# Quantized transformer block: patch tokens, causal attention, gated feed-forward, on five engines

A Trainium2 kernel in raw Bass, and a series of changes to it. Each change is traced through the code, then its result is given.

The kernel turns image patches into normalised tokens, joins them with text tokens, and runs attention over 68 tokens per batch entry, then a gated feed-forward layer. Each engine has its own instruction stream, and named semaphores order all sharing of the SBUF `arena` and of the eight PSUM banks. Attention runs as 4 turns of 16 units: PE computes scores, DVE takes negated row maxima, Pool splits them into three bf16 parts and stages values in `vst`, ACT takes exponentials and copies results out. `step` pipelines these stages on PE with lags of 0, 1, 3 and 4 units. After each turn the row sums are moved by DMA and inverted on DVE; Pool multiplies them into the results of the first three turns, and ACT biases the results.

## The inputs

The reference program's inputs, by name, type and shape:

~~~text
x: float32 [32, 3, 96, 96]
txt: float32 [32, 32, 256]
L0_tok_g1: float32 [768]
L0_tok_b1: float32 [768]
L0_tok_W_mlp: float32 [768, 256]
L0_tok_b_mlp: float32 [256]
L0_tok_g2: float32 [256]
L0_tok_b2: float32 [256]
L0_attn_Wqkv: float32 [768, 256]
L0_attn_bqkv: float32 [768]
L0_attn_Wproj: float32 [256, 256]
L0_attn_bproj: float32 [256]
L0_ffn_w_gate: float32 [768, 256]
L0_ffn_w_up: float32 [768, 256]
L0_ffn_w_down: float32 [256, 768]
~~~

## The kernel

This version passes the check below. Parts that the changes do not touch are left out, as marked.

~~~python
from contextlib import ExitStack
import concourse.bass as bass
from concourse import mybir
from concourse.bass_isa import ReduceOp
P = 128
B, CH, IMG = 32, 3, 96
PS = 16
GRID = IMG // PS
N_IMG, N_TXT = GRID * GRID, 32
T = N_IMG + N_TXT
TOK = B * T
NT = TOK // P
D = 256
DC = D // P
PD = PS * PS * CH
KC = PD // P
HEADS, HD = 16, 16
HID = 768
MC = HID // P
LEN_Q = CH * PS * IMG
HALF_B = B // 2
TP = HALF_B * GRID
BG = 4
NBG = B // BG
GT = BG * T
PAIRS = 2 * BG
UNITS = 16
TURNS = HEADS // 4
MROW = 96
MPARTS = 3
KROWS = MROW + MPARTS * PAIRS
MRING = 4
MAGIC = 12582912.0
MAGIC16 = MAGIC / 65536.0
NEG = -1e30
LN_EPS, TOK_EPS = 1e-5, -1e-5
f32, bf16, f16 = mybir.dt.float32, mybir.dt.bfloat16, mybir.dt.float16
ALU, ACT, AX = mybir.AluOpType, mybir.ActivationFunctionType, mybir.AxisListType
class Chain:
    def __init__(self, eng, sem):
        self.eng, self.sem, self.n, self.more = eng, sem, 0, 0
    def __call__(self, ins):
        self.n += 1
        ins.then_inc(self.sem, 1)
        self.eng.wait_ge(self.sem, self.n + self.more)
    def enter(self, turn, per_turn):
        self.start, self.more = self.n, (turn - 1) * per_turn
    def leave(self, turns, per_turn):
        assert self.n - self.start == per_turn, (self.n - self.start, per_turn)
        self.n, self.more = self.start + turns * per_turn, 0
def program(nc, x, txt, g1, b1, W_mlp, b_mlp, g2, b2, Wqkv, bqkv, Wproj, bproj, w_gate, w_up, w_down,
            scratch, out):
    ctx = ExitStack()
    with ctx:
        def sb(name, shape, dt=f32):
            return ctx.enter_context(nc.sbuf_tensor(name, shape, dt))
        sems = {}
        def sem(name):
            if name not in sems:
                sems[name] = ctx.enter_context(nc.semaphore(name))
            return sems[name]
        h = sb("h", [P, NT, D])
        ffn_w = sb("ffn_w", [P, 3, 1536])
        wqkvT = sb("wqkvT", [P, DC, 3 * D], bf16)
        wprojT = sb("wprojT", [P, TURNS, D], bf16)
        ident = sb("ident", [P, P])
        ident16 = sb("ident16", [P, P], bf16)
        bproj_b = sb("bproj_b", [P, D])
        pick = sb("pick", [KROWS, T], bf16)
        zero = sb("zero", [T, 1])
        negm = sb("negm", [T, 2, PAIRS])
        negm_r = sb("negm_r", [T, 2, PAIRS])
        negm_p = sb("negm_p", [T, 2, MPARTS * PAIRS], bf16)
        qk_bias = sb("qk_bias", [P, 4])
        v_bias = sb("v_bias", [P, TURNS])
        v_sel = sb("v_sel", [P, 4])
        v_rows = sb("v_rows", [P, 1])
        sc = sb("sc", [P, 64])
        st = sb("st", [P, NT * 6])
        mv = sb("mv", [P, NT, 2])
        rs = sb("rs", [P, 5, NT])
        mxs = sb("mxs", [P, 64])
        g1c = sb("g1c", [P, KC])
        b1c = sb("b1c", [P, KC])
        wsc = sb("wsc", [P, 3, 2, 48])
        arena = sb("arena", [P, 39936])
        def at(byte, cols, dt=f32, rows=P):
            size = {f32: 4, bf16: 2, f16: 2}[dt]
            assert byte % 4 == 0 and byte + cols * size <= 39936 * 4
            v = arena[0:rows, byte // 4:(byte + cols * size) // 4]
            return v if dt == f32 else v.bitcast(dt)
        xt = [at(18432 * t, 4608, rows=TP).rearrange("p (s w q) -> p s w q", s=48, w=GRID) for t in (0, 1)]
        xn = [at(36864 + 18432 * t, 4608, rows=TP).rearrange("p (w f) -> p w f", w=GRID) for t in (0, 1)]
        xT = [at(73728 + 2304 * k, KC * TP).rearrange("p (k t) -> p k t", k=KC) for k in (0, 1)]
        w_tok = at(78336, KC * D).rearrange("p (k d) -> p k d", k=KC)
        w_tokg = at(84480, KC * D).rearrange("p (k d) -> p k d", k=KC)
        b1_e = at(90624, KC * TP).rearrange("p (k t) -> p k t", k=KC)
        y = [at(92928 + 6144 * t, GRID * D, rows=TP).rearrange("p (w d) -> p w d", w=GRID) for t in (0, 1)]
        g2_b, b2_b, bmlp_b, bias_b = (at(105216 + 1024 * k, D, rows=TP) for k in range(4))
        qkv_raw = at(109312, 1536)
# ... lines 101 to 107 left out
        qk = [[at(36864 + 8704 * (2 * a + b), 2 * TOK, f16).rearrange("p (m n) -> p m n", m=2)
               for b in (0, 1)] for a in (0, 1)]
        vals = at(71680, B * D, rows=T).rearrange("p (b f) -> p b f", b=B)
        qb = [at(104448 + 8704 * s, 2 * TOK, f16).rearrange("p (j n) -> p j n", j=2) for s in (0, 1)]
        ks = [at(121856 + 4352 * s, TOK, f16) for s in (0, 1)]
        pt = [at(130560 + 2176 * s, PAIRS * T, rows=T) for s in (0, 1)]
        vst = at(149760, 512, rows=T).rearrange("p (s n) -> p s n", s=2)
        mask_q = at(151808, GT, bf16, rows=T)
        mask_k = at(152352, MRING * PAIRS * T, bf16, rows=KROWS).rearrange(
            "p (r n) -> p r n", r=MRING)
        own = at(156704, PAIRS * T, bf16)
# ... lines 119 to 130 left out
        ps = ctx.enter_context(nc.psum_tensor("ps", [P, 8, 512], f32))
        def ps16(bank):
            return ps[:, bank, :].bitcast(bf16)
# ... lines 134 to 138 left out
        C = {n: sc[:, k:k + 1] for k, n in enumerate(names)}
# ... lines 140 to 142 left out
        QUADS = [(0, 4), (4, 8), (8, 12), (12, 16), (16, 17)]
        TWOS = [(t, min(t + 2, NT)) for t in range(0, NT, 2)]
        def ring(k):
            return k % MRING
        def shift_sums(sp, i):
            sp.wait_ge(sem("o_out"), UNITS * (i + 1))
            if i:
                sp.wait_ge(sem("o_scaled"), i)
            for g in range(4):
                sp.dma_start(sums[32 * g:32 * g + 16, :],
                             ot[32 * g + 16:32 * g + 32, TOK * i:TOK * (i + 1)]).then_inc(
                    sem("sums_in"), 16)
        def x8_out(dve, V, n):
            a, b = QUADS[n]
            dve.wait_ge(sem("x8_T"), n + 1)
            V.tensor_copy(x8T[:, :, P * a:P * b],
                          ps16(n % 2)[:, 0:2 * P * (b - a)].rearrange("p (c n) -> p c n", c=DC)).then_inc(
                sem("x8T"), 1)
# ... lines 161 to 163 left out
            def load_x(t):
                for r in range(GRID):
                    sp.dma_start(
                        arena[HALF_B * r:HALF_B * (r + 1), 4608 * t:4608 * (t + 1)].rearrange(
                            "p (c f) -> p c f", c=CH),
                        x[HALF_B * t:HALF_B * (t + 1), :, PS * r:PS * (r + 1), :].rearrange(
                            "b c r w -> b c (r w)")).then_inc(sem(f"x_in{t}"), 16)
# ... lines 171 to 195 left out
            def fill(hp):
                s, m, row = hp % 2, hp // 4, 32 * (hp % 4)
                for c in range(4):
                    sp.dma_start(ks[s][32 * c:32 * c + 32, :], qk[1][c % 2][row:row + 32, m, :]).then_inc(
                        sem(f"qk_filled{s}"), 16)
                    for j in (0, 1):
                        sp.dma_start(qb[s][32 * c + 16 * j:32 * c + 16 * j + 16, j, :],
                                     qk[0][c // 2][row + 16 * j:row + 16 * j + 16, m, :]).then_inc(
                            sem(f"qk_filled{s}"), 16)
# ... lines 205 to 226 left out
        def _(pool):
            chain = Chain(pool, sem("pool_chain"))
            def spread(v, rows):
                return v.rearrange("(a n) -> a n", a=1).broadcast_to([rows, v.shape[0]])
            for dst, src in ((g1c[:, :], g1), (b1c[:, :], b1)):
                v = src.rearrange("(a p c) -> c p a", a=2, c=CH)
# ... lines 233 to 237 left out
            pool.dma_start(qk_bias[:, :], bqkv[0:2 * D].rearrange("(m p) -> p m", p=P),
                           allow_slow_non_contiguous=True).then_inc(
                sem("bias_in"), 16)
            chain(pool.memset(v_bias[:, :], 0.0))
            for g in range(4):
                pool.dma_start(v_bias[32 * g:32 * g + 16, :],
                               bqkv[2 * D:3 * D].rearrange("(i g p) -> g p i", g=4, p=HD)[g],
                               allow_slow_non_contiguous=True).then_inc(
                    sem("bias_in"), 16)
            chain(pool.memset(ident[:, :], 0.0))
            chain(pool.affine_select(out=ident[:, :], in_=ident[:, :], compare_op=ALU.not_equal, fill=1.0,
                                     base=0, pattern=[[-1, P]], channel_multiplier=1))
            pool.tensor_copy(ident16[:, :], ident[:, :]).then_inc(sem("ident"), 1)
            pool.memset(C["magic"], MAGIC).then_inc(sem("consts"), 1)
            chain(pool.memset(zero[:, :], 0.0))
            pool.memset(C["nmagic"], -MAGIC).then_inc(sem("consts"), 1)
            chain(pool.memset(v_sel[:, :], 1.0))
            chain(pool.affine_select(out=v_sel[:, :], in_=v_sel[:, :], compare_op=ALU.is_ge, fill=0.0, base=0,
                                     pattern=[[-32, 4]], channel_multiplier=1))
            chain(pool.affine_select(out=v_sel[:, :], in_=v_sel[:, :], compare_op=ALU.is_ge, fill=0.0,
                                     base=HD - 1, pattern=[[32, 4]], channel_multiplier=-1))
            chain(pool.memset(mask_q[:, :], 0.0))
            chain(pool.affine_select(out=mask_q[:, :], in_=mask_q[:, :], compare_op=ALU.is_ge, fill=NEG,
                                     base=0, pattern=[[0, BG], [-1, T]], channel_multiplier=1))
            chain(pool.memset(mask_k[:, :, :], 0.0))
            chain(pool.affine_select(out=mask_k[0:T, :, :], in_=mask_k[0:T, :, :], compare_op=ALU.is_ge,
                                     fill=NEG, base=0, pattern=[[0, MRING * PAIRS], [1, T]],
                                     channel_multiplier=-1))
            chain(pool.memset(pick[:, :], 0.0))
            chain(pool.affine_select(out=pick[:, :], in_=pick[:, :], compare_op=ALU.not_equal, fill=1.0,
                                     base=0, pattern=[[-1, T]], channel_multiplier=1))
            chain(pool.memset(pick[MROW:KROWS, :], 1.0))
            chain(pool.memset(own[:, :], 0.0))
            for part in range(MPARTS):
                chain(pool.affine_select(out=own[:, :], in_=own[:, :], compare_op=ALU.not_equal, fill=1.0,
                                         base=-MROW - PAIRS * part, pattern=[[-1, PAIRS], [0, T]],
                                         channel_multiplier=1))
            pool.memset(vst[:, :, :], 1.0).then_inc(sem("masks"), 1)
            for n, (key, raw) in enumerate((("qkv", qkv_raw), ("proj", proj_raw))):
                pool.wait_ge(sem("w_max"), n + 1)
                pool.partition_all_reduce(C[f"am{n}"], C[f"am{n}"], P, ReduceOp.absmax).then_inc(
                    sem("w_allmax"), 1)
                pool.wait_ge(sem("w_scale"), n + 1)
                chain(pool.tensor_scalar(raw, raw, C["i" + key], MAGIC, ALU.mult, ALU.add))
                if n == 0:
                    pool.tensor_scalar(qkv_int, raw.rearrange("p (r f) -> p r f", r=6), 1.0, -MAGIC,
                                       ALU.mult, ALU.add).then_inc(sem("w_int"), 1)
                else:
                    chain(pool.memset(proj_int, 0.0))
                    for r in range(2):
                        pool.tensor_scalar(proj_int[:, r, :, 0:HD],
                                           raw[:, D * r:D * (r + 1)].rearrange("p (h e) -> p h e", e=HD),
                                           1.0, -MAGIC, ALU.mult, ALU.add).then_inc(sem("w_int"), 1)
            def ffn_weight(k):
                w = ffn_w[:, k, :].rearrange("p (b e) -> p b e", e=32)
                t = wtmp.rearrange("p (b e) -> p b e", e=32)
                pool.wait_ge(sem("blk_scale"), k + 1)
                chain(pool.tensor_tensor(t, w, wsc[:, k, 1, :].unsqueeze(2).broadcast_to([P, 48, 32]), ALU.mult))
                chain(pool.tensor_scalar(wtmp, wtmp, 1.0, MAGIC, ALU.mult, ALU.add))
                chain(pool.tensor_scalar(wtmp, wtmp, 1.0, -MAGIC, ALU.mult, ALU.add))
                pool.tensor_tensor(w, t, wsc[:, k, 0, :].unsqueeze(2).broadcast_to([P, 48, 32]), ALU.mult).then_inc(
                    sem("ffn_w"), 1)
                pool.wait_ge(sem("ffn_w"), k + 1)
            def all_max(key, ready, n):
                pool.wait_ge(sem(ready), n)
                pool.partition_all_reduce(C[key], C[key], P, ReduceOp.absmax).then_inc(
                    sem(f"{key}_all"), 1)
            all_max("bmx", "bias_max", 1)
            ffn_weight(0)
            ffn_weight(1)
            all_max("am2", "x1_max", 1)
            pool.wait_ge(sem("w_T"), 2)
            for s in (0, 1):
                pool.memset(qb[s], 0.0).then_inc(sem("qb_zeroed"), 1)
            for n in range(8):
                m, half = n // 2, n % 2
                which, tile = m % 2, m // 2
                pool.wait_ge(sem("qk_f32"), n + 1)
                pool.tensor_scalar(qk[which][0][:, tile, 1088 * half:1088 * (half + 1)], qk32[n % 2],
                                   1.0, 0.0, ALU.mult, ALU.add).then_inc(sem("qk_high"), 1)
            pool.memset(sums, 1.0).then_inc(sem("sums_set"), 1)
            def stage_values(i, k):
                s, bg, j0 = k % 2, k % 8, 32 * (k // 8)
                if not (isinstance(i, int) and i == 0 and k < 2):
                    pool.wait_ge(sem("pv_done"), UNITS * i + k - 1)
                pool.wait_ge(sem("vals"), B // 2)
                pool.tensor_copy(
                    vst[:, s, :].rearrange("p (b j e) -> p b j e", b=BG, j=2)[:, :, :, 0:HD],
                    vals[:, BG * bg:BG * (bg + 1), :].rearrange("p b (t f) -> p b t f", t=TURNS)[
                        :, :, bass.ds(i, 1), j0:j0 + 32].rearrange("p b t (j e) -> p b (t j) e", j=2)
                ).then_inc(sem("vst_ready"), 1)
            def split_maxima(i, k):
                s = k % 2
                pool.wait_ge(sem("negm"), UNITS * i + k + 1)
                if not (isinstance(i, int) and i == 0 and k < 2):
                    pool.wait_ge(sem("mt_done"), UNITS * i + k - 1)
                n0, r, p = negm[:, s, :], negm_r[:, s, :], negm_p[:, s, :]
                zeros = zero[:, :].broadcast_to([T, PAIRS])
                chain(pool.tensor_tensor(p[:, 0:8], n0, zeros, ALU.add))
                chain(pool.tensor_tensor(r[:, 0:8], n0, p[:, 0:8], ALU.subtract))
                chain(pool.tensor_tensor(p[:, 8:16], r[:, 0:8], zeros, ALU.add))
                pool.tensor_tensor(p[:, 16:24], r[:, 0:8], p[:, 8:16], ALU.subtract).then_inc(
                    sem("negm_parts"), 1)
            def scale_o(i):
                pool.wait_ge(sem("sums_inv"), i)
                pool.wait_ge(sem("sums_in"), 64)
                pool.tensor_tensor(ot[:, bass.ds((i - 1) * TOK, TOK)], ot[:, bass.ds((i - 1) * TOK, TOK)],
                                   sums, ALU.mult).then_inc(sem("o_scaled"), 1)
            for k in range(UNITS):
                split_maxima(0, k)
                if k >= 2:
                    stage_values(0, k - 2)
            with pool.Fori(1, TURNS) as i:
                chain.enter(i, 3 * UNITS)
                for k in range(UNITS):
                    split_maxima(i, k)
                    stage_values(i - 1 if k < 2 else i, (k - 2) % UNITS)
                    if k == 8:
                        scale_o(i)
                chain.leave(TURNS - 1, 3 * UNITS)
            for k in (UNITS - 2, UNITS - 1):
                stage_values(TURNS - 1, k)
            ffn_weight(2)
            all_max("am3", "o_max", TURNS)
            all_max("am4", "x2_max", 1)
            all_max("am5", "gate_max", 1)
            for n in range(NBG):
                pool.wait_ge(sem("gate_y"), n + 1)
                g = gate[:, :, GT * n:GT * (n + 1)]
                pool.tensor_scalar(g, g, 1.0, -MAGIC, ALU.mult, ALU.add).then_inc(sem("gate_int"), 1)
            all_max("am6", "h_max", 1)
            all_max("amu", "u_max", 1)
            pool.wait_ge(sem("rh"), 1)
            for n in range(NBG):
                g = gate[:, :, GT * n:GT * (n + 1)]
                pool.tensor_scalar(g, g, C["rh"], MAGIC, ALU.mult, ALU.add).then_inc(sem("hid_y"), 1)
            all_max("am7", "p_max", 1)
        @block.scalar
        def _(act):
            chain = Chain(act, sem("act_chain"))
            def root(n, rows, a, b):
                act.wait_ge(sem("var"), n)
                act.activation(rs[0:rows, 1, a:b], rs[0:rows, 0, a:b], ACT.Sqrt).then_inc(sem("root"), 1)
            act.wait_ge(sem("consts"), 2)
            def norm(g):
                t, w = tok_groups[g]
                act.activation(xn[t][:, w, :].rearrange("p (s q) -> p s q", q=PS), xt[t][:, :, w, :],
                               ACT.Identity, bias=rs[0:TP, 4, w + GRID * t:w + GRID * t + 1],
                               scale=rs[0:TP, 3, w + GRID * t:w + GRID * t + 1]).then_inc(sem("xn"), 1)
            root(1, TP, 0, GRID)
            act.wait_ge(sem("rstd"), 1)
            norm(0)
            for g in range(12):
                if g == 3:
                    root(2, TP, GRID, 2 * GRID)
                if g + 1 == GRID:
                    act.wait_ge(sem("rstd"), 2)
                if g + 1 < 12:
                    norm(g + 1)
                act.wait_ge(sem("xn_T"), g + 1)
                if g >= 2:
                    act.wait_ge(sem("tok_mm"), g - 1)
                b0 = 2 * (g % 2)
                act.activation(xT[g % 2].rearrange("p (a k) t -> p a (k t)", a=2),
                               ps[:, b0:b0 + 2, 0:3 * TP], ACT.Copy).then_inc(sem("xT"), 1)
                if g == 7:
                    root(3, TP, 0, GRID)
            root(4, TP, GRID, 2 * GRID)
            act.wait_ge(sem("w_T"), 1)
            act.activation(wqkvT[:, 0, :], ps16(0)[:, 0:3 * D], ACT.Copy).then_inc(sem("wqkvT"), 1)
# ... lines 408 to 418 left out
            act.wait_ge(sem("ix"), 1)
            for a, b in QUADS:
                act.activation(x1[:, a:b, :], x1[:, a:b, :], ACT.Identity, bias=C["magic"],
                               scale=C["ix"]).then_inc(sem("x1_y"), 1)
            act.wait_ge(sem("qk_scale"), 1)
            for n in range(8):
# ... lines 425 to 430 left out
                act.activation(qk32[n % 2].rearrange("p (a n) -> p a n", a=4),
                               ps[:, 4 * (n % 2):4 * (n % 2) + 4, 0:GT], ACT.Identity,
                               bias=qk_bias[:, 2 * which + tile:2 * which + tile + 1],
                               scale=C["sk" if which else "sq"]).then_inc(sem("qk_f32"), 1)
            for n in range(B // 2):
                act.wait_ge(sem("v_mm"), n + 1)
                act.activation(vals[:, 2 * n:2 * n + 2, :],
                               ps[0:T, n % 8, :].rearrange("p (b f) -> p b f", b=2),
                               ACT.Copy).then_inc(sem("vals"), 1)
            def exps(i, k):
                s = k % 2
                act.wait_ge(sem("st_done"), UNITS * i + k + 1)
                if not (isinstance(i, int) and i == 0 and k < 2):
                    act.wait_ge(sem("pv_done"), UNITS * i + k - 1)
                act.activation(pt[s].rearrange("p (a n) -> p a n", a=2), ps[0:T, 4:6, 0:GT], ACT.Exp,
                               scale=C["if2"][0:T]).then_inc(sem("probs"), 1)
            def out_o(i, k):
                r = 64 * (k // 8)
                act.wait_ge(sem("pv_done"), UNITS * i + k + 1)
                act.wait_ge(sem("v_mm"), B // 2)
                act.activation(ot[r:r + 64, bass.ds(TOK * i + GT * (k % 8), GT)], ps[r:r + 64, 6, 0:GT],
                               ACT.Copy).then_inc(sem("o_out"), 1)
            def bias_o(i, a=0, b=TOK):
                act.wait_ge(sem("o_scaled"), i)
                act.wait_ge(sem("bias_in"), 80)
                act.activation(ot[:, bass.ds((i - 1) * TOK + a, b - a)],
                               ot[:, bass.ds((i - 1) * TOK + a, b - a)], ACT.Identity,
                               bias=v_bias[:, bass.ds(i - 1, 1)], scale=C["sv"]).then_inc(sem("o_biased"), 1)
            act.wait_ge(sem("bias_in"), 80)
            for k in range(UNITS):
                exps(0, k)
                if k:
                    out_o(0, k - 1)
            with act.Fori(1, TURNS) as i:
                for k in range(UNITS):
                    exps(i, k)
                    out_o(i - 1 if k == 0 else i, (k - 1) % UNITS)
                    if k == 13:
                        bias_o(i)
            out_o(TURNS - 1, UNITS - 1)
            bias_o(TURNS)
            act.wait_ge(sem("io"), 1)
            for n, (a, b) in enumerate(QUADS):
                o = ot.rearrange("p (i n) -> p i n", i=TURNS)[:, :, P * a:P * b]
                act.activation(o, o, ACT.Identity, bias=C["magic"], scale=C["io"]).then_inc(sem("o_y"), 1)
# ... lines 476 to 482 left out
                for t in range(a, b):
                    act.activation(x2[:, t, :], h[:, t, :], ACT.Identity, bias=rs[:, 4, t:t + 1],
                                   scale=rs[:, 3, t:t + 1]).then_inc(sem("x2"), 1)
            act.wait_ge(sem("ix2"), 1)
            for n, (a, b) in enumerate(TWOS):
                act.activation(x2[:, a:b, :], x2[:, a:b, :], ACT.Identity, bias=C["magic"],
                               scale=C["ix2"]).then_inc(sem("x2_y"), 1)
            def out_ffn(which, dst, n, m, first):
                act.wait_ge(sem(f"{which}_mm"), 3 * n + m + 1)
                act.wait_ge(sem("o8"), len(QUADS))
                act.activation(dst[:, 2 * m:2 * m + 2, bass.ds(GT * n, GT)], ps[:, 2 * m:2 * m + 2, 0:GT],
                               ACT.Copy).then_inc(sem(f"{which}_out"), 1)
            def gate_y(n):
                g = gate[:, :, bass.ds(GT * n, GT)]
                act.activation(g, g, ACT.Identity, bias=C["magic"], scale=C["rg"]).then_inc(sem("gate_y"), 1)
            def sigmoid(n):
                act.wait_ge(sem("gate_int"), n + 1)
                if n >= 2:
                    act.wait_ge(sem("hid"), n - 1)
                act.activation(sig[n % 2], gate[:, :, GT * n:GT * (n + 1)], ACT.Sigmoid,
                               scale=C["sg"]).then_inc(sem("sigm"), 1)
# ... lines 504 to 527 left out
        def _(dve):
            chain = Chain(dve, sem("dve_chain"))
            V = nc.vector
            def rstd(n, rows, a, b, eps):
                r = [rs[0:rows, k, a:b] for k in range(5)]
                V.tensor_scalar(r[0], mv[0:rows, a:b, 1], 1.0, eps, ALU.mult, ALU.add).then_inc(sem("var"), 1)
                dve.wait_ge(sem("root"), n)
                chain(V.reciprocal(r[2], r[1]))
                chain(V.tensor_tensor(r[1], r[2], r[2], ALU.mult))
                chain(V.tensor_tensor(r[1], r[1], r[0], ALU.mult))
                chain(V.tensor_scalar(r[1], r[1], -0.5, 1.5, ALU.mult, ALU.add))
                chain(V.tensor_tensor(r[3], r[2], r[1], ALU.mult))
                V.scalar_tensor_tensor(r[4], mv[0:rows, a:b, 0], -1.0, r[3], ALU.mult, ALU.mult).then_inc(
                    sem("rstd"), 1)
            def scale(mx, s, inv, qmax, least):
                chain(V.tensor_scalar(C[s], C[mx], 1.0 / qmax, least, ALU.mult, ALU.max))
                ins = V.reciprocal(C[inv], C[s])
                return ins
            dve.wait_ge(sem("param_in"), 16 * 10)
            V.tensor_copy(b1_e, b1c[:, :].unsqueeze(2).broadcast_to([P, KC, TP])).then_inc(sem("b1_e"), 1)
            def x_stats(t):
                dve.wait_ge(sem(f"x_in{t}"), 96)
                for w in range(GRID):
                    for a in (0, 1):
                        chain(V.bn_stats(st[0:TP, 12 * w + 6 * a:12 * w + 6 * a + 6],
                                         xt[t][:, 24 * a:24 * (a + 1), w, :]))
                    chain(V.bn_aggr(mv[0:TP, GRID * t + w, :], st[0:TP, 12 * w:12 * w + 12]))
                rstd(t + 1, TP, GRID * t, GRID * (t + 1), TOK_EPS)
            x_stats(0)
            dve.wait_ge(sem("wtok_in"), 48)
            V.tensor_tensor(w_tokg, w_tok, g1c[:, :].unsqueeze(2).broadcast_to([P, KC, D]), ALU.mult).then_inc(
                sem("wtok_g"), 1)
            x_stats(1)
            dve.wait_ge(sem("bias_mm"), 1)
            chain(V.tensor_tensor(bias_b, ps[0:TP, 6, 0:D], bmlp_b, ALU.add))
            for n, (name, raw, key) in enumerate((("wqkv_in", qkv_raw, "qkv"), ("wproj_in", proj_raw, "proj"))):
                dve.wait_ge(sem(name), 16)
                V.tensor_reduce(C[f"am{n}"], raw, axis=AX.X, op=ALU.max, apply_absolute_value=True).then_inc(
                    sem("w_max"), 1)
            dve.wait_ge(sem("bias_in"), 80)
            V.tensor_reduce(C["bmx"], qk_bias[:, :], axis=AX.X, op=ALU.max, apply_absolute_value=True).then_inc(
                sem("bias_max"), 1)
            for n, key in enumerate(("qkv", "proj")):
                dve.wait_ge(sem("w_allmax"), n + 1)
                scale(f"am{n}", "s" + key, "i" + key, 127.0, 1e-8).then_inc(sem("w_scale"), 1)
            for k in range(3):
                dve.wait_ge(sem(f"ffn_in{k}"), 16)
# ... lines 575 to 579 left out
            def y_group(g):
                t, w = tok_groups[g]
                dve.wait_ge(sem("tok_mm"), g + 1)
                yy = y[t][:, w, :]
                ins = V.tensor_tensor(yy, ps[0:TP, 4 + g % 2, 0:D], bias_b, ALU.add)
                ins.then_inc(sem("y_out"), 1)
                dve.wait_ge(sem("y_out"), g + 1)
                chain(V.bn_stats(st[0:TP, 0:6], yy))
                chain(V.bn_aggr(mv[0:TP, GRID * t + w, :], st[0:TP, 0:6]))
            def y_norm(t):
                rstd(3 + t, TP, GRID * t, GRID * (t + 1), TOK_EPS)
                dve.wait_ge(sem("rstd"), 3 + t)
                for w in range(GRID):
                    c = GRID * t + w
                    chain(V.tensor_scalar(y[t][:, w, :], y[t][:, w, :], rs[0:TP, 3, c:c + 1],
                                          rs[0:TP, 4, c:c + 1], ALU.mult, ALU.add))
                chain(V.tensor_tensor(y[t], y[t], g2_b.unsqueeze(1).broadcast_to([TP, GRID, D]), ALU.mult))
                V.tensor_tensor(y[t], y[t], b2_b.unsqueeze(1).broadcast_to([TP, GRID, D]), ALU.add).then_inc(
                    sem("tok_out"), 1)
            for g in range(12):
# ... lines 600 to 603 left out
            def layer_norm(n, first, a, b, name, dst, col):
                for t in range(a, b):
                    chain(V.bn_stats(st[:, 6 * t:6 * t + 6], h[:, t, :]))
                    chain(V.bn_aggr(mv[:, t, :], st[:, 6 * t:6 * t + 6]))
                rstd(first + n, P, a, b, LN_EPS)
                dve.wait_ge(sem(name), b)
                chain(V.tensor_reduce(mxs[:, col:col + 1], dst[:, a:b, :], axis=AX.XY, op=ALU.max,
                                      apply_absolute_value=True))
            for n, (a, b) in enumerate(LN1):
                dve.wait_ge(sem(f"h_in{n}"), 16)
                layer_norm(n, 5, a, b, "x1", x1, n)
            V.tensor_reduce(C["am2"], mxs[:, 0:2], axis=AX.X, op=ALU.max).then_inc(sem("x1_max"), 1)
            dve.wait_ge(sem("am2_all"), 1)
            scale("am2", "sx", "ix", 127.0, 1e-8).then_inc(sem("ix"), 1)
# ... lines 618 to 630 left out
            dve.wait_ge(sem("masks"), 1)
            chain(V.tensor_reduce(v_rows[:, :], v_sel[:, :], axis=AX.X, op=ALU.add))
            V.tensor_tensor(C["sv"], C["t0"], v_rows[:, :], ALU.mult).then_inc(sem("qk_scale"), 1)
            for n, (a, b) in enumerate(QUADS):
                dve.wait_ge(sem("x1_y"), n + 1)
                V.tensor_scalar(x8[:, a:b, :], x1[:, a:b, :], -MAGIC, None, ALU.add).then_inc(sem("x8"), 1)
                if n:
                    x8_out(dve, V, n - 1)
            x8_out(dve, V, len(QUADS) - 1)
            for n in range(8):
                m, half = n // 2, n % 2
# ... lines 642 to 644 left out
                V.tensor_tensor(qk[which][1][:, tile, cols], qk32[n % 2], qk[which][0][:, tile, cols],
                                ALU.subtract).then_inc(sem("qk_low"), 1)
            for a, b in QUADS:
                chain(V.tensor_tensor(h[:, a:b, :], h[:, a:b, :],
                                      bproj_b[:, :].unsqueeze(1).broadcast_to([P, b - a, D]), ALU.add))
            def row_max(i, k):
                b0 = 2 * (k % 2)
                dve.wait_ge(sem("s_done"), UNITS * i + k + 1)
                if not (isinstance(i, int) and i == 0 and k < 2):
                    dve.wait_ge(sem("negm_parts"), UNITS * i + k - 1)
                V.tensor_reduce(negm[:, k % 2, :].rearrange("p (a r) -> p a r", a=2),
                                ps[0:T, b0:b0 + 2, 0:GT].rearrange("p a (r k) -> p a r k", k=T),
                                axis=AX.X, op=ALU.max, negate=True).then_inc(sem("negm"), 1)
            def place(i, k):
                dve.wait_ge(sem("mt_done"), UNITS * i + k + 1)
                if not (isinstance(i, int) and i == 0 and k < MRING):
                    dve.wait_ge(sem("st_done"), UNITS * i + k + 1 - MRING)
                r = ring(k)
                V.tensor_tensor(
                    mask_k[MROW:KROWS, r, :].rearrange("p (r q) -> p r q", q=T),
                    ps16(7)[MROW:KROWS, 0:T].unsqueeze(1).broadcast_to([MPARTS * PAIRS, PAIRS, T]),
                    own[MROW:KROWS, :].rearrange("p (r q) -> p r q", q=T), ALU.mult).then_inc(sem("rows"), 1)
            def sums_inv(i):
                dve.wait_ge(sem("sums_in"), 64 * i)
                V.reciprocal(sums, sums).then_inc(sem("sums_inv"), 1)
            def o_max(i):
                dve.wait_ge(sem("o_biased"), i)
                dve.wait_ge(sem("x1_max"), 1)
                V.tensor_reduce(mxs[:, bass.ds(i - 1, 1)], ot[:, bass.ds((i - 1) * TOK, TOK)], axis=AX.X,
                                op=ALU.max, apply_absolute_value=True).then_inc(sem("o_max"), 1)
            for k in range(UNITS):
                row_max(0, k)
                if k:
                    place(0, k - 1)
            with dve.Fori(1, TURNS) as i:
                for k in range(UNITS):
                    row_max(i, k)
                    place(i - 1 if k == 0 else i, (k - 1) % UNITS)
                    if k == 6:
                        sums_inv(i)
                    if k == 15:
                        o_max(i)
            place(TURNS - 1, UNITS - 1)
            dve.wait_ge(sem("sums_in"), 64 * TURNS)
            last = ot[:, (TURNS - 1) * TOK:TURNS * TOK]
            V.reciprocal(sums, sums).then_inc(sem("sums_inv"), 1)
# ... lines 691 to 701 left out
            otv = ot.rearrange("p (i n) -> p i n", i=TURNS)
            for n, (a, b) in enumerate(QUADS):
                dve.wait_ge(sem("o_y"), n + 1)
                V.tensor_scalar(o8[:, :, P * a:P * b], otv[:, :, P * a:P * b], -MAGIC, None, ALU.add).then_inc(
                    sem("o8"), 1)
            for n, (a, b) in enumerate(LN2):
                for t in range(a, b):
                    dve.wait_ge(sem("proj_mm"), t + 1)
                    V.scalar_tensor_tensor(h[:, t, :], ps[:, t % 4, 0:D], C["sop"], h[:, t, :], ALU.mult,
                                           ALU.add).then_inc(sem("h2"), 1)
                dve.wait_ge(sem("h2"), b)
                layer_norm(n, 7, a, b, "x2", x2, n)
            V.tensor_reduce(C["am4"], mxs[:, 0:len(LN2)], axis=AX.X, op=ALU.max).then_inc(sem("x2_max"), 1)
            dve.wait_ge(sem("am4_all"), 1)
            scale("am4", "sx2", "ix2", 32767.0, 1e-12).then_inc(sem("ix2"), 1)
            for n, (a, b) in enumerate(TWOS):
                dve.wait_ge(sem("x2_T"), n + 1)
                V.tensor_scalar(x2T[:, :, P * a:P * b],
                                ps[:, n % 4, 0:2 * P * (b - a)].rearrange("p (c n) -> p c n", c=DC),
                                -MAGIC, None, ALU.add).then_inc(sem("x2T"), 1)
            def part_max(which, src, n, m):
                dve.wait_ge(sem(f"{which}_out"), 3 * n + m + 1)
                dve.wait_ge(sem("x2_max"), 1)
                V.tensor_reduce(mxs[:, bass.ds(3 * n + m, 1)], src[:, 2 * m:2 * m + 2, bass.ds(GT * n, GT)],
                                axis=AX.XY, op=ALU.max, apply_absolute_value=True).then_inc(
                    sem(f"{which}_pmax"), 1)
            with dve.Fori(0, NBG) as n:
                for m in range(3):
                    part_max("gate", gate, n, m)
            dve.wait_ge(sem("gate_pmax"), 24)
            V.tensor_reduce(C["am5"], mxs[:, 0:24], axis=AX.X, op=ALU.max).then_inc(sem("gate_max"), 1)
            dve.wait_ge(sem("am5_all"), 1)
            def rescale(mx, unit_scale, s, r):
                chain(V.tensor_scalar(C["t0"], C[mx], unit_scale, 1.0 / 32767.0, ALU.mult, ALU.mult))
                chain(V.tensor_scalar(C[s], C["t0"], 1e-12, None, ALU.max))
                chain(V.reciprocal(C["t1"], C[s]))
                return V.tensor_tensor(C[r], C["t1"], unit_scale, ALU.mult)
            rescale("am5", C["sx2"], "sg", "rg").then_inc(sem("rg"), 1)
            def hidden(n):
                s, g = sig[n % 2], gate[:, :, GT * n:GT * (n + 1)]
                dve.wait_ge(sem("sigm"), n + 1)
                chain(V.tensor_scalar(s, s, 65535.0 / 65536.0, MAGIC16, ALU.min, ALU.add))
                chain(V.tensor_scalar(s, s, -MAGIC16, None, ALU.add))
                V.tensor_tensor(g, s, g, ALU.mult).then_inc(sem("hid"), 1)
                dve.wait_ge(sem("hid"), n + 1)
                chain(V.tensor_reduce(mxs[:, 32 + n:33 + n], g, axis=AX.XY, op=ALU.max,
                                      apply_absolute_value=True))
# ... lines 749 to 774 left out
            def prod_y(t):
                u = up[:, :, P * t:P * (t + 1)]
                V.tensor_scalar(u, u, C["ro"], MAGIC, ALU.mult, ALU.add).then_inc(sem("prod_y"), 1)
            def final(t):
                dve.wait_ge(sem("down_mm"), t + 1)
                V.scalar_tensor_tensor(h[:, t, :], ps[:, t % 4, 0:D], C["soo"], h[:, t, :], ALU.mult,
                                       ALU.add).then_inc(sem("final"), 1)
            for t in range(NT):
                prod_y(t)
# ... lines 784 to 788 left out
        def _(pe):
            mm, tr = nc.tensor.matmul, nc.tensor.transpose
            pe.wait_ge(sem("ident"), 1)
            def tok_T(g):
                t, w = tok_groups[g]
                pe.wait_ge(sem("xn"), g + 1)
                if g >= 2:
                    pe.wait_ge(sem("xT"), g - 1)
                for k in range(KC):
                    ins = tr(ps[:, 2 * (g % 2) + k // 3, TP * (k % 3):TP * (k % 3 + 1)],
                             xn[t][:, w, P * k:P * (k + 1)], ident[0:TP, 0:TP])
                ins.then_inc(sem("xn_T"), 1)
# ... lines 801 to 829 left out
            for n, (a, b) in enumerate(QUADS):
# ... lines 831 to 837 left out
                ins.then_inc(sem("x8_T"), 1)
            pe.wait_ge(sem("x8T"), len(QUADS))
            pe.wait_ge(sem("wprojT"), 1)
            for n in range(8):
# ... lines 842 to 852 left out
            for n in range(B // 2):
# ... lines 854 to 856 left out
                else:
                    pe.wait_ge(sem("vals"), n - 7)
                for b in range(2):
                    for c in range(DC):
                        ins = mm(ps[0:T, n % 8, D * b:D * (b + 1)], x8T[:, c, T * (2 * n + b):T * (2 * n + b + 1)],
                                 wqkvT[:, c, 2 * D:3 * D], start=c == 0, stop=c == DC - 1)
                ins.then_inc(sem("v_mm"), 1)
            pe.wait_ge(sem("vals"), B // 2)
            pe.wait_ge(sem("masks"), 1)
            def scores(i, k):
# ... lines 867 to 878 left out
            def maxima(i, k):
                pe.wait_ge(sem("negm_parts"), UNITS * i + k + 1)
                if not (isinstance(i, int) and i == 0 and k < 1):
                    pe.wait_ge(sem("rows"), UNITS * i + k)
                tr(ps16(7)[MROW:KROWS, 0:T], negm_p[:, k % 2, :], ident16[0:T, 0:T]).then_inc(
                    sem("mt_done"), 1)
# ... lines 885 to 910 left out
            def step(i, k, until=UNITS):
                for f, lag in ((scores, 0), (maxima, 1), (scores_T, 3), (values, 4)):
                    if lag <= k and k - lag < until:
                        f(i, k - lag)
                    elif k < lag and not isinstance(i, int):
                        f(i - 1, k - lag + UNITS)
# ... lines 917 to 938 left out
            for n, (a, b) in enumerate(QUADS):
                pe.wait_ge(sem("o8"), n + 1)
                for t in range(a, b):
                    if t >= 4:
# ... lines 943 to 948 left out
            for n, (a, b) in enumerate(TWOS):
# ... lines 950 to 956 left out
                ins.then_inc(sem("x2_T"), 1)
            pe.wait_ge(sem("x2T"), len(TWOS))
            pe.wait_ge(sem("ffnwT"), 9)
            def hidden_mm(which, w, n, first):
                for m in range(3):
                    if not first:
                        pe.wait_ge(sem(f"{which}_out"), 3 * n + m - 2)
                    for a in (0, 1):
                        for c in range(DC):
                            ins = mm(ps[:, 2 * m + a, 0:GT], w[:, c, P * (2 * m + a):P * (2 * m + a + 1)],
                                     x2T[:, c, bass.ds(GT * n, GT)], start=c == 0, stop=c == DC - 1)
                    ins.then_inc(sem(f"{which}_mm"), 1)
# ... lines 969 to 984 left out
_INS = ['x', 'txt', 'L0_tok_g1', 'L0_tok_b1', 'L0_tok_W_mlp', 'L0_tok_b_mlp', 'L0_tok_g2', 'L0_tok_b2',
        'L0_attn_Wqkv', 'L0_attn_bqkv', 'L0_attn_Wproj', 'L0_attn_bproj', 'L0_ffn_w_gate', 'L0_ffn_w_up',
        'L0_ffn_w_down']
def kernel(**inputs):
# ... lines 989 to 994 left out
    for name in _INS:
        a = _np.ascontiguousarray(inputs[name])
        arrays[f"in_{name}"] = a
        args.append(nc.dram_tensor(f"in_{name}", a.shape, _mybir.dt.from_np(a.dtype), kind="ExternalInput").ap())
    args.append(nc.dram_tensor("token_scratch", (B, T, D), _mybir.dt.float32).ap())
    args.append(nc.dram_tensor("out_0", (B, T, D), _mybir.dt.float32, kind="ExternalOutput").ap())
# ... lines 1001 to 1004 left out
~~~

## The check

Each version is built for the chip and then run in the instruction-level simulator with its race detector on. The run must end, and the outputs must be finite and agree with the reference within bounds. A version can fail by a data race (a PSUM bank conflict among them), a semaphore race, a deadlock, NaN or inf, wrong values, a read of memory that it has not written, or a refusal by the build. The simulator fills memory that was never written with NaN and refuses most reads of bytes that still belong to an earlier tile.

## Change 1, to the kernel above

This one passes the check and is taken as given; a later change starts from it.

~~~diff
--- before.py
+++ after.py
@@ -1,7 +1,6 @@
 from contextlib import ExitStack
 import concourse.bass as bass
 from concourse import mybir
-from concourse.bass_isa import ReduceOp
 P = 128
 B, CH, IMG = 32, 3, 96
 PS = 16
@@ -275,7 +274,7 @@
             pool.memset(vst[:, :, :], 1.0).then_inc(sem("masks"), 1)
             for n, (key, raw) in enumerate((("qkv", qkv_raw), ("proj", proj_raw))):
                 pool.wait_ge(sem("w_max"), n + 1)
-                pool.partition_all_reduce(C[f"am{n}"], C[f"am{n}"], P, ReduceOp.absmax).then_inc(
+                pool.partition_all_reduce(C[f"am{n}"], C[f"am{n}"], P, bass.bass_isa.ReduceOp.absmax).then_inc(
                     sem("w_allmax"), 1)
                 pool.wait_ge(sem("w_scale"), n + 1)
                 chain(pool.tensor_scalar(raw, raw, C["i" + key], MAGIC, ALU.mult, ALU.add))
@@ -300,7 +299,7 @@
                 pool.wait_ge(sem("ffn_w"), k + 1)
             def all_max(key, ready, n):
                 pool.wait_ge(sem(ready), n)
-                pool.partition_all_reduce(C[key], C[key], P, ReduceOp.absmax).then_inc(
+                pool.partition_all_reduce(C[key], C[key], P, bass.bass_isa.ReduceOp.absmax).then_inc(
                     sem(f"{key}_all"), 1)
             all_max("bmx", "bias_max", 1)
             ffn_weight(0)
~~~

## Change 2, to the kernel above

~~~diff
--- before.py
+++ after.py
@@ -67,7 +67,6 @@
         ident16 = sb("ident16", [P, P], bf16)
         bproj_b = sb("bproj_b", [P, D])
         pick = sb("pick", [KROWS, T], bf16)
-        zero = sb("zero", [T, 1])
         negm = sb("negm", [T, 2, PAIRS])
         negm_r = sb("negm_r", [T, 2, PAIRS])
         negm_p = sb("negm_p", [T, 2, MPARTS * PAIRS], bf16)
@@ -249,7 +248,6 @@
                                      base=0, pattern=[[-1, P]], channel_multiplier=1))
             pool.tensor_copy(ident16[:, :], ident[:, :]).then_inc(sem("ident"), 1)
             pool.memset(C["magic"], MAGIC).then_inc(sem("consts"), 1)
-            chain(pool.memset(zero[:, :], 0.0))
             pool.memset(C["nmagic"], -MAGIC).then_inc(sem("consts"), 1)
             chain(pool.memset(v_sel[:, :], 1.0))
             chain(pool.affine_select(out=v_sel[:, :], in_=v_sel[:, :], compare_op=ALU.is_ge, fill=0.0, base=0,
@@ -316,47 +314,38 @@
                 pool.tensor_scalar(qk[which][0][:, tile, 1088 * half:1088 * (half + 1)], qk32[n % 2],
                                    1.0, 0.0, ALU.mult, ALU.add).then_inc(sem("qk_high"), 1)
             pool.memset(sums, 1.0).then_inc(sem("sums_set"), 1)
-            def stage_values(i, k):
+            pool.wait_ge(sem("vals"), B // 2)
+            def unit(i, k):
                 s, bg, j0 = k % 2, k % 8, 32 * (k // 8)
                 if not (isinstance(i, int) and i == 0 and k < 2):
                     pool.wait_ge(sem("pv_done"), UNITS * i + k - 1)
-                pool.wait_ge(sem("vals"), B // 2)
                 pool.tensor_copy(
                     vst[:, s, :].rearrange("p (b j e) -> p b j e", b=BG, j=2)[:, :, :, 0:HD],
                     vals[:, BG * bg:BG * (bg + 1), :].rearrange("p b (t f) -> p b t f", t=TURNS)[
                         :, :, bass.ds(i, 1), j0:j0 + 32].rearrange("p b t (j e) -> p b (t j) e", j=2)
                 ).then_inc(sem("vst_ready"), 1)
-            def split_maxima(i, k):
-                s = k % 2
                 pool.wait_ge(sem("negm"), UNITS * i + k + 1)
                 if not (isinstance(i, int) and i == 0 and k < 2):
                     pool.wait_ge(sem("mt_done"), UNITS * i + k - 1)
                 n0, r, p = negm[:, s, :], negm_r[:, s, :], negm_p[:, s, :]
-                zeros = zero[:, :].broadcast_to([T, PAIRS])
-                chain(pool.tensor_tensor(p[:, 0:8], n0, zeros, ALU.add))
+                chain(pool.tensor_copy(p[:, 0:8], n0))
                 chain(pool.tensor_tensor(r[:, 0:8], n0, p[:, 0:8], ALU.subtract))
-                chain(pool.tensor_tensor(p[:, 8:16], r[:, 0:8], zeros, ALU.add))
+                chain(pool.tensor_copy(p[:, 8:16], r[:, 0:8]))
                 pool.tensor_tensor(p[:, 16:24], r[:, 0:8], p[:, 8:16], ALU.subtract).then_inc(
                     sem("negm_parts"), 1)
             def scale_o(i):
                 pool.wait_ge(sem("sums_inv"), i)
-                pool.wait_ge(sem("sums_in"), 64)
                 pool.tensor_tensor(ot[:, bass.ds((i - 1) * TOK, TOK)], ot[:, bass.ds((i - 1) * TOK, TOK)],
                                    sums, ALU.mult).then_inc(sem("o_scaled"), 1)
             for k in range(UNITS):
-                split_maxima(0, k)
-                if k >= 2:
-                    stage_values(0, k - 2)
+                unit(0, k)
             with pool.Fori(1, TURNS) as i:
                 chain.enter(i, 3 * UNITS)
                 for k in range(UNITS):
-                    split_maxima(i, k)
-                    stage_values(i - 1 if k < 2 else i, (k - 2) % UNITS)
+                    unit(i, k)
                     if k == 8:
                         scale_o(i)
                 chain.leave(TURNS - 1, 3 * UNITS)
-            for k in (UNITS - 2, UNITS - 1):
-                stage_values(TURNS - 1, k)
             ffn_weight(2)
             all_max("am3", "o_max", TURNS)
             all_max("am4", "x2_max", 1)
@@ -447,12 +436,10 @@
             def out_o(i, k):
                 r = 64 * (k // 8)
                 act.wait_ge(sem("pv_done"), UNITS * i + k + 1)
-                act.wait_ge(sem("v_mm"), B // 2)
                 act.activation(ot[r:r + 64, bass.ds(TOK * i + GT * (k % 8), GT)], ps[r:r + 64, 6, 0:GT],
                                ACT.Copy).then_inc(sem("o_out"), 1)
             def bias_o(i, a=0, b=TOK):
                 act.wait_ge(sem("o_scaled"), i)
-                act.wait_ge(sem("bias_in"), 80)
                 act.activation(ot[:, bass.ds((i - 1) * TOK + a, b - a)],
                                ot[:, bass.ds((i - 1) * TOK + a, b - a)], ACT.Identity,
                                bias=v_bias[:, bass.ds(i - 1, 1)], scale=C["sv"]).then_inc(sem("o_biased"), 1)
@@ -489,7 +476,6 @@
                                scale=C["ix2"]).then_inc(sem("x2_y"), 1)
             def out_ffn(which, dst, n, m, first):
                 act.wait_ge(sem(f"{which}_mm"), 3 * n + m + 1)
-                act.wait_ge(sem("o8"), len(QUADS))
                 act.activation(dst[:, 2 * m:2 * m + 2, bass.ds(GT * n, GT)], ps[:, 2 * m:2 * m + 2, 0:GT],
                                ACT.Copy).then_inc(sem(f"{which}_out"), 1)
             def gate_y(n):
@@ -669,7 +655,6 @@
                 V.reciprocal(sums, sums).then_inc(sem("sums_inv"), 1)
             def o_max(i):
                 dve.wait_ge(sem("o_biased"), i)
-                dve.wait_ge(sem("x1_max"), 1)
                 V.tensor_reduce(mxs[:, bass.ds(i - 1, 1)], ot[:, bass.ds((i - 1) * TOK, TOK)], axis=AX.X,
                                 op=ALU.max, apply_absolute_value=True).then_inc(sem("o_max"), 1)
             for k in range(UNITS):
@@ -721,7 +706,6 @@
                                 -MAGIC, None, ALU.add).then_inc(sem("x2T"), 1)
             def part_max(which, src, n, m):
                 dve.wait_ge(sem(f"{which}_out"), 3 * n + m + 1)
-                dve.wait_ge(sem("x2_max"), 1)
                 V.tensor_reduce(mxs[:, bass.ds(3 * n + m, 1)], src[:, 2 * m:2 * m + 2, bass.ds(GT * n, GT)],
                                 axis=AX.XY, op=ALU.max, apply_absolute_value=True).then_inc(
                     sem(f"{which}_pmax"), 1)
~~~

The change merges `stage_values` and `split_maxima` into `unit`, replaces the additions of `zero` by copies, and deletes or hoists several waits. Two things are to be checked: whether the `pv_done` count that `unit` awaits before incrementing `negm_parts` is reachable in the order in which `step` runs `maxima` and `values`, and whether other waits still imply each deleted wait.

`unit(i, k)` first waits for `pv_done` at `UNITS * i + k - 1`, except in units 0 and 1 of turn 0; only after that does it split the maxima and increment `negm_parts`. On PE, `step` runs `scores`, `maxima`, `scores_T` and `values` with lags 0, 1, 3 and 4. So `maxima(0, 2)` belongs to step 3, ahead of `scores_T(0, 0)`, and `values(0, 0)`, the first unit that `pv_done` counts, belongs to step 4.

Units 0 and 1 bring `negm_parts` to 2. Pool then stops in `unit(0, 2)` for `pv_done` at 1. PE stops in `maxima(0, 2)` for `negm_parts` at 3. The third increment stands behind Pool's wait and `values(0, 0)` stands behind PE's, so neither count moves.

The deleted waits are not involved. ACT has itself waited for `v_mm` at 16 and `bias_in` at 80, `sums_inv` follows `sums_in`, and the `o8`, `x1_max` and `x2_max` waits come after turn 0 in the ACT and DVE streams. The program deadlocks in turn 0.

Verdict: it deadlocks.

Result: the version deadlocked.

~~~text
DeadlockException: Deadlock detected!
simulate(): machine quiescent with 10 timeline(s) still parked — deadlock:
  Core 0: PE waits for PL, PL waits for PE.
  The program has branches, so an instruction said to be still to come may never run.
  Core 0: PE is stuck at I-3447 (EventSemaphore, just before kernel.py:867): negm_parts (Sem146) is 2 and must be >= 3. PL I-413 (TensorTensor, kernel.py:334) would add 1, but comes 5 instructions after I-404, where PL is stuck; 29 more instructions would add to it.
  Core 0: PL is stuck at I-404 (TensorCopy, kernel.py:322): pv_done (Sem147) is 0 and must be >= 1. PE I-3487 (Matmult, kernel.py:891) would add 1, but comes 35 instructions after I-3447, where PE is stuck; 31 more instructions would add to it.
[cut]
~~~

## Change 3, on top of change 1

~~~diff
--- before.py
+++ after.py
@@ -331,15 +331,13 @@
                 if not (isinstance(i, int) and i == 0 and k < 2):
                     pool.wait_ge(sem("mt_done"), UNITS * i + k - 1)
                 n0, r, p = negm[:, s, :], negm_r[:, s, :], negm_p[:, s, :]
-                zeros = zero[:, :].broadcast_to([T, PAIRS])
-                chain(pool.tensor_tensor(p[:, 0:8], n0, zeros, ALU.add))
+                chain(pool.tensor_copy(p[:, 0:8], n0))
                 chain(pool.tensor_tensor(r[:, 0:8], n0, p[:, 0:8], ALU.subtract))
-                chain(pool.tensor_tensor(p[:, 8:16], r[:, 0:8], zeros, ALU.add))
+                chain(pool.tensor_copy(p[:, 8:16], r[:, 0:8]))
                 pool.tensor_tensor(p[:, 16:24], r[:, 0:8], p[:, 8:16], ALU.subtract).then_inc(
                     sem("negm_parts"), 1)
             def scale_o(i):
                 pool.wait_ge(sem("sums_inv"), i)
-                pool.wait_ge(sem("sums_in"), 64)
                 pool.tensor_tensor(ot[:, bass.ds((i - 1) * TOK, TOK)], ot[:, bass.ds((i - 1) * TOK, TOK)],
                                    sums, ALU.mult).then_inc(sem("o_scaled"), 1)
             for k in range(UNITS):
~~~

The change turns two additions of `zeros` in `split_maxima` into `tensor_copy` and deletes the `sums_in` wait in `scale_o`. Two things are to be checked: whether `sums_inv` alone orders the read of `sums` in `scale_o` after the DMA writes counted by `sums_in`, and whether the copies into `negm_p` give the same bf16 parts with the same `chain` count.

`shift_sums` issues four DMAs per turn, each adding 16, so `sums_in` grows by 64 a turn. On DVE, `sums_inv(i)` waits for `sums_in` at `64 * i`, then inverts `sums` in place and raises `sums_inv`. `scale_o(i)` waits for `sums_inv` at i, with i from 1 to 3. When that holds, DVE has already seen at least 64 and its own write is complete, so the deleted wait on 64 was implied. The next DMAs into `sums` still wait for `o_scaled` at i.

The Trainium skill, page "GPSIMD Engine Reference", states that ordinary elementwise work computes in fp32. Adding 0.0 returns `n0`, and the copy converts the same value into the same bf16 columns of `negm_p`; a differing sign of zero adds nothing. `r` is still `n0` minus the stored part, so the three parts describe the same maximum.

Each `split_maxima` keeps three `chain` calls: copy, subtract, copy. Sixteen units give 48, which is the `3 * UNITS` asserted by `chain.leave`.

Verdict: it passes the check.

Result: the version passed the check.

## Change 4, on top of change 3

~~~diff
--- before.py
+++ after.py
@@ -1,6 +1,7 @@
 from contextlib import ExitStack
 import concourse.bass as bass
 from concourse import mybir
+from concourse.bass_isa import ReduceOp
 P = 128
 B, CH, IMG = 32, 3, 96
 PS = 16
@@ -66,7 +67,6 @@
         ident16 = sb("ident16", [P, P], bf16)
         bproj_b = sb("bproj_b", [P, D])
         pick = sb("pick", [KROWS, T], bf16)
-        zero = sb("zero", [T, 1])
         negm = sb("negm", [T, 2, PAIRS])
         negm_r = sb("negm_r", [T, 2, PAIRS])
         negm_p = sb("negm_p", [T, 2, MPARTS * PAIRS], bf16)
@@ -248,7 +248,6 @@
                                      base=0, pattern=[[-1, P]], channel_multiplier=1))
             pool.tensor_copy(ident16[:, :], ident[:, :]).then_inc(sem("ident"), 1)
             pool.memset(C["magic"], MAGIC).then_inc(sem("consts"), 1)
-            chain(pool.memset(zero[:, :], 0.0))
             pool.memset(C["nmagic"], -MAGIC).then_inc(sem("consts"), 1)
             chain(pool.memset(v_sel[:, :], 1.0))
             chain(pool.affine_select(out=v_sel[:, :], in_=v_sel[:, :], compare_op=ALU.is_ge, fill=0.0, base=0,
@@ -274,7 +273,7 @@
             pool.memset(vst[:, :, :], 1.0).then_inc(sem("masks"), 1)
             for n, (key, raw) in enumerate((("qkv", qkv_raw), ("proj", proj_raw))):
                 pool.wait_ge(sem("w_max"), n + 1)
-                pool.partition_all_reduce(C[f"am{n}"], C[f"am{n}"], P, bass.bass_isa.ReduceOp.absmax).then_inc(
+                pool.partition_all_reduce(C[f"am{n}"], C[f"am{n}"], P, ReduceOp.absmax).then_inc(
                     sem("w_allmax"), 1)
                 pool.wait_ge(sem("w_scale"), n + 1)
                 chain(pool.tensor_scalar(raw, raw, C["i" + key], MAGIC, ALU.mult, ALU.add))
@@ -299,7 +298,7 @@
                 pool.wait_ge(sem("ffn_w"), k + 1)
             def all_max(key, ready, n):
                 pool.wait_ge(sem(ready), n)
-                pool.partition_all_reduce(C[key], C[key], P, bass.bass_isa.ReduceOp.absmax).then_inc(
+                pool.partition_all_reduce(C[key], C[key], P, ReduceOp.absmax).then_inc(
                     sem(f"{key}_all"), 1)
             all_max("bmx", "bias_max", 1)
             ffn_weight(0)
@@ -315,18 +314,16 @@
                 pool.tensor_scalar(qk[which][0][:, tile, 1088 * half:1088 * (half + 1)], qk32[n % 2],
                                    1.0, 0.0, ALU.mult, ALU.add).then_inc(sem("qk_high"), 1)
             pool.memset(sums, 1.0).then_inc(sem("sums_set"), 1)
-            def stage_values(i, k):
+            pool.wait_ge(sem("vals"), B // 2)
+            def unit(i, k):
                 s, bg, j0 = k % 2, k % 8, 32 * (k // 8)
                 if not (isinstance(i, int) and i == 0 and k < 2):
                     pool.wait_ge(sem("pv_done"), UNITS * i + k - 1)
-                pool.wait_ge(sem("vals"), B // 2)
                 pool.tensor_copy(
                     vst[:, s, :].rearrange("p (b j e) -> p b j e", b=BG, j=2)[:, :, :, 0:HD],
                     vals[:, BG * bg:BG * (bg + 1), :].rearrange("p b (t f) -> p b t f", t=TURNS)[
                         :, :, bass.ds(i, 1), j0:j0 + 32].rearrange("p b t (j e) -> p b (t j) e", j=2)
                 ).then_inc(sem("vst_ready"), 1)
-            def split_maxima(i, k):
-                s = k % 2
                 pool.wait_ge(sem("negm"), UNITS * i + k + 1)
                 if not (isinstance(i, int) and i == 0 and k < 2):
                     pool.wait_ge(sem("mt_done"), UNITS * i + k - 1)
@@ -341,19 +338,14 @@
                 pool.tensor_tensor(ot[:, bass.ds((i - 1) * TOK, TOK)], ot[:, bass.ds((i - 1) * TOK, TOK)],
                                    sums, ALU.mult).then_inc(sem("o_scaled"), 1)
             for k in range(UNITS):
-                split_maxima(0, k)
-                if k >= 2:
-                    stage_values(0, k - 2)
+                unit(0, k)
             with pool.Fori(1, TURNS) as i:
                 chain.enter(i, 3 * UNITS)
                 for k in range(UNITS):
-                    split_maxima(i, k)
-                    stage_values(i - 1 if k < 2 else i, (k - 2) % UNITS)
+                    unit(i, k)
                     if k == 8:
                         scale_o(i)
                 chain.leave(TURNS - 1, 3 * UNITS)
-            for k in (UNITS - 2, UNITS - 1):
-                stage_values(TURNS - 1, k)
             ffn_weight(2)
             all_max("am3", "o_max", TURNS)
             all_max("am4", "x2_max", 1)
@@ -385,9 +377,8 @@
             act.wait_ge(sem("rstd"), 1)
             norm(0)
             for g in range(12):
-                if g == 3:
+                if g + 1 == GRID:
                     root(2, TP, GRID, 2 * GRID)
-                if g + 1 == GRID:
                     act.wait_ge(sem("rstd"), 2)
                 if g + 1 < 12:
                     norm(g + 1)
@@ -444,12 +435,10 @@
             def out_o(i, k):
                 r = 64 * (k // 8)
                 act.wait_ge(sem("pv_done"), UNITS * i + k + 1)
-                act.wait_ge(sem("v_mm"), B // 2)
                 act.activation(ot[r:r + 64, bass.ds(TOK * i + GT * (k % 8), GT)], ps[r:r + 64, 6, 0:GT],
                                ACT.Copy).then_inc(sem("o_out"), 1)
             def bias_o(i, a=0, b=TOK):
                 act.wait_ge(sem("o_scaled"), i)
-                act.wait_ge(sem("bias_in"), 80)
                 act.activation(ot[:, bass.ds((i - 1) * TOK + a, b - a)],
                                ot[:, bass.ds((i - 1) * TOK + a, b - a)], ACT.Identity,
                                bias=v_bias[:, bass.ds(i - 1, 1)], scale=C["sv"]).then_inc(sem("o_biased"), 1)
~~~

The change merges `stage_values` and `split_maxima` into `unit`, moves `root(2, ...)` to `g + 1 == GRID`, and tidies waits, `zero` and an import. Two things are to be checked: whether the `pv_done` wait before `negm_parts` in `unit` is reachable in the order of `step`, and whether the `tok_mm` waits ahead of `root(2, ...)` can be met without that root.

`unit(0, 0)` and `unit(0, 1)` skip the `pv_done` wait and bring `negm_parts` to 2. `unit(0, 2)` needs `pv_done` at 1 before it gives the third, while `step` puts `maxima(0, 2)`, which needs three, in step 3 and `values(0, 0)` in step 4. That circle is closed, but Pool reaches `unit` only after its `w_max` waits, which DVE serves after `x_stats(1)`. An earlier stop is met first.

`x_stats(1)` ends in `rstd`, where DVE waits for `root` at 2. ACT now issues `root(2, TP, GRID, 2 * GRID)` at g = 5, so it must first complete g = 4, which needs `xn_T` at 5 and `tok_mm` at 3. `y_group(g)` reads bank `4 + g % 2`, so token group 2 returns to bank 4, and PE can fill it only after `y_group(0)` has raised `y_out` to 1. DVE comes to `y_group` after `x_stats(1)`.

So `y_out` stays 0, `tok_mm` stays 2, ACT cannot leave g = 4, `root` stays 1, and DVE never reaches `y_group(0)`. The token stage deadlocks.

Verdict: it deadlocks.

Result: the version deadlocked.

~~~text
DeadlockException: Deadlock detected!
simulate(): machine quiescent with 48 timeline(s) still parked — deadlock:
  core 0 I-1051: parked on SemWait { wait: SyncWait { sync_type: semaphore, id: 171, ant_name: Some("xn_T"), wait_mode: sem_ge_imm, wait_value: Some(5), wait_reg: None }, receive_overhead_ns: 4 }
  core 0 I-1862: parked on SemWait { wait: SyncWait { sync_type: semaphore, id: 168, ant_name: Some("root"), wait_mode: sem_ge_imm, wait_value: Some(2), wait_reg: None }, receive_overhead_ns: 7 }
  core 0 I-1864: parked on DeviceAcquire { device: Engine { engine: DVE, component: WAIT_STAGE }, role: OTHER, parts: DeviceParts { mask: 65535, mode: 0 } }
  core 0 I-1866: parked on DeviceAcquire { device: Engine { engine: DVE, component: WAIT_STAGE }, role: OTHER, parts: DeviceParts { mask: 65535, mode: 0 } }
[cut]
~~~
